# A change to a kernel

A Trainium2 kernel in raw Bass. Each change is traced through the code before it is run; then its result is given, and at the end why.

## The inputs

From the reference program:

~~~python
kernel_name = 'mk_gnn_resnorm_d1_gnn_r8_36cd62'
_drawn_inputs = setup_inputs
def setup_inputs(seed: int=0):
    np.random.seed(seed)
    _w = jnp.asarray
    def _rec_inputs():
        import jax
        import jax.numpy as jnp
        _gk = jax.random.key(seed)
        x = -0.000202 + 1 * jax.random.normal(jax.random.fold_in(_gk, 1), (12500, 128), jnp.float32)
        _s = jax.random.randint(jax.random.fold_in(_gk, 2), (100000,), 0, 12500, jnp.int32)
        _d = jax.random.randint(jax.random.fold_in(_gk, 3), (100000,), 0, 12500, jnp.int32)
        _loop = jnp.arange(12500, dtype=jnp.int32)
        src = jnp.concatenate([_s, _d, _loop])
        dst = jnp.concatenate([_d, _s, _loop])
        _o = jnp.argsort(dst, stable=True)
        src = src[_o]
        dst = dst[_o]
        edge_attr_128 = -4.21973e-05 + 0.999841 * jax.random.normal(jax.random.fold_in(_gk, 11), (212500, 128), jnp.float32)
        return (x, src, dst, edge_attr_128)
    x, src, dst, edge_attr_128 = _rec_inputs()
    def _L0_gnn_setup():
        import jax, jax.numpy as jnp
        import numpy as np
        NUM_HEADS = 8
        BN_EPS = 1e-05
        ATTN_EPS = 1e-06
        key = jax.random.key(seed)
        N, E, D = (6250, 75000, 128)
        ks = jax.random.split(key, 7)
        s = 1.0 / np.sqrt(D).astype(np.float32)
        return {'x': jax.random.normal(ks[0], (N, D), jnp.float32), 'edge_attr': jax.random.normal(ks[1], (E, D), jnp.float32), 'WQ': jax.random.normal(ks[2], (D, D), jnp.float32) * s, 'WK': jax.random.normal(ks[3], (D, D), jnp.float32) * s, 'WV': jax.random.normal(ks[4], (D, D), jnp.float32) * s, 'WE': jax.random.normal(ks[5], (D, D), jnp.float32) * s, 'bn_gamma': jnp.ones((D,), jnp.float32), 'bn_beta': jnp.zeros((D,), jnp.float32), 'edge_index': jax.random.randint(ks[6], (2, E), 0, N, dtype=jnp.int32)}
    _L0_gnn_all = _L0_gnn_setup()
    _L0_gnn_in = {k: v for k, v in _L0_gnn_all.items() if k in ('WQ', 'WK', 'WV', 'WE', 'bn_gamma', 'bn_beta')}
    del _L0_gnn_all
    return {'x': x, 'src': src, 'dst': dst, 'edge_attr_128': edge_attr_128, 'L0_gnn_WQ': _L0_gnn_in['WQ'], 'L0_gnn_WK': _L0_gnn_in['WK'], 'L0_gnn_WV': _L0_gnn_in['WV'], 'L0_gnn_WE': _L0_gnn_in['WE'], 'L0_gnn_bn_gamma': _L0_gnn_in['bn_gamma'], 'L0_gnn_bn_beta': _L0_gnn_in['bn_beta']}
def setup_inputs(seed=0):
    import zlib
    import numpy as np
    out = dict(_drawn_inputs(seed))
    spreads = {'L0_gnn_bn_gamma': (1.0, 0.2), 'L0_gnn_bn_beta': (0.0, 0.1)}
    factors = {}
    for name, (base, spread) in spreads.items():
        noise = np.random.default_rng([zlib.crc32(name.encode()), seed]).standard_normal(out[name].shape)
        drawn = base * np.exp(spread * noise) if base else spread * noise
        out[name] = jnp.asarray(drawn.astype(out[name].dtype))
    for name, factor in factors.items():
        out[name] = (out[name] * factor).astype(out[name].dtype)
    return out
~~~

## The kernel

This version passes the check below. Parts that the changes do not touch are left out, as marked.

~~~python
P = 128
HEADS = 8
TILES = 4
EG = P * TILES
WIN = 42
PARTS = 3
ROWS = WIN * PARTS
# ... lines 8 to 22 stand in the diff
SHIFT = 8
REACH = 640
HALF = 128
FAR = -(1 << 20)
E_REAL = 212500
# ... lines 28 to 30 left out
def build(nc, x, xT, src, dst, dst_rows, first, first_tiles, edgeT, wq, wk, wv, we, gamma, beta, out):
# ... lines 32 to 39 left out
    N, D = out.shape
    NX = xT.shape[1]
    NG = edgeT.shape[0] * QUAD
    NT = NG * TILES
    E = E_REAL
    DH = D // HEADS
    KV = 2 * D
    TURNS = NG // SLOTS
    LAST_TILES = -(-(E - (NG - 1) * EG) // P)
    CHUNKS = -(-N // NB)
    SWEEP = -(-N // (2 * HALF))
    NPAD = SWEEP * 2 * HALF
    LASTB = N - (TURNS - 1) * BLK
    MOST = LASTB // TILES
    ZW = BLK + REACH + WIN
    PIECE = TILES * KV
    ROOM0 = SLOTS - LIFT
# ... lines 57 to 63 stand in the diff
        def bank(name):
            return ctx.enter_context(nc.psum_tensor(name, [P, 512], F32))
        def sem(name):
            return ctx.enter_context(nc.semaphore(name))
        kv_rows = nc.dram_tensor("kv_rows", (N, KV), F32).ap()
        q_rows = nc.dram_tensor("q_rows", (NX, PARTS * D), BF16).ap()
        q_parts = q_rows.rearrange("n (k d) -> (n k) d", k=PARTS)
        rel_rows = nc.dram_tensor("rel_rows", (NG, EG), BF16).ap()
        z_far = nc.dram_tensor("z_far", (HEADS, N), F32).ap()
# ... lines 73 to 75 left out
        agg_ps = [bank(f"agg_ps{b}") for b in range(2)]
        aux_ps = bank("aux_ps")
        msg_ps = [agg_ps[b][:, 0:WIN] for b in range(2)]
        z_ps = [agg_ps[b][0:HEADS, 64:64 + WIN] for b in range(2)]
# ... lines 80 to 86 stand in the diff
        q_ps = [aux_ps, spare_ps]
        yT_ps = [spare_ps] + qe_ps + eh_ps + agg_ps + [aux_ps]
        acc = sb("acc", [P, NPAD])
        ring = sb("ring", [P, SLOTS * PIECE])
        kv = ring[:, :].rearrange("p (s j d) -> p s j d", s=SLOTS, j=TILES)
        ea = sb("ea", [P, EARS, EG])
        src_t = sb("src_t", [P, NT], I32)
        rel_t = sb("rel_t", [P, NT])
        dst_t = rel_t[:, :].bitcast(I32)
        first_t = sb("first_t", [P, NG], I32)
        ident = sb("ident", [P, P])
        centre = sb("centre", [P, P])
        ones = sb("ones", [P, 1])
        iota = sb("iota", [P, HALF])
        iota_i = sb("iota_i", [P, HALF], I32)
        minus_w = sb("minus_w", [P, 1])
        sel0 = sb("sel0", [2 * HEADS, HEADS])
        w_kv = sb("w_kv", [P, KV])
        w_q = sb("w_q", [P, D])
        we_sb = sb("we_sb", [P, D])
        gam = sb("gam", [P, 1])
# ... lines 108 to 111 left out
        inside = sb("inside", [P, 1])
        stray_i = sb("stray_i", [1, 1], I32)
# ... lines 114 to 116 left out
        onehot = sb("onehot", [P, 8, TILES, WIN])
# ... lines 118 to 124 left out
        z_live = sb("z_live", [P, ZW])
# ... lines 126 to 136 left out
        ZP = 80
        zeros = ea[0:ZP, 0:3, :].rearrange("p s e -> p (s e)")[:, 0:HEADS * N // ZP]
# ... lines 139 to 141 left out
        KVB = 8
        TP = NT // P
        dst_r = sb("dst_r", [P, NT], I32)[:, :]
        rel_r = rel_wide[:, :, :].rearrange("p s e -> p (s e)")[:, 0:NT]
        first_r, low_r, high_r, mid_r = (sb(f"{k}_r", [P, TP], I32) for k in ("first", "low", "high", "mid"))
        turn_r, lag_r, end_r = (sb(f"{k}_r", [P, TP]) for k in ("turn", "lag", "end"))
        steps_i = xq[:, BLK - WIN:BLK].bitcast(I32)
        steps = xq[:, BLK - 2 * WIN:BLK - WIN]
        tile_i = xq[:, 0:TP * TURNS].bitcast(I32)
        raw = sb("raw", [P, RAWS, EG])
        MORE = KVB - ROOM0 - RAWS
        more_raw = onehot[:, :, :, :].rearrange("p s j w -> p (s j w)")[:, 0:MORE * EG].rearrange("p (s e) -> p s e", e=EG)
        assert MORE <= AHEAD
        lift_x = [xs[:, :], z_wide[:, :, :].rearrange("p q d -> p (q d)")]
        lift_t = [spare_ps, aux_ps]
# ... lines 157 to 163 stand in the diff
        BANKS = len(yT_ps)
        PAIRS = TURNS // 2
        o_rows = ring[:, (ROOM0 - 2) * PIECE:ROOM0 * PIECE].rearrange("p (s j d) -> p s j d", s=4, j=TILES)
# ... lines 167 to 171 left out
        idx_landed = [sem(f"idx_landed{k}") for k in range(3)]
# ... lines 173 to 176 left out
        proj_low = sem("proj_low")
        proj_high = sem("proj_high")
        kv_stored = [sem(f"kv_stored{s}") for s in range(KVB)]
        setup_step = sem("setup_step")
        inside_done = sem("inside_done")
        inside_sum = sem("inside_sum")
        stray_known = sem("stray_known")
        acc_clear = sem("acc_clear")
        zeros_made = sem("zeros_made")
# ... lines 186 to 191 left out
        q_rem = sem("q_rem")
# ... lines 193 to 203 left out
        rel_made = sem("rel_made")
# ... lines 205 to 219 left out
        fin_x = sem("fin_x")
        fin_z = sem("fin_z")
        z_turned = sem("z_turned")
        z_shifted = sem("z_shifted")
        z_moved = sem("z_moved")
        zr_done = sem("zr_done")
        zw_done = sem("zw_done")
        rT_turned = sem("rT_turned")
        att_done = sem("att_done")
        h_done = sem("h_done")
# ... lines 230 to 247 left out
        st_src, st_dst, st_safe = (sb(f"st_{k}", [P, TILES], I32) for k in ("src", "dst", "safe"))
# ... lines 249 to 256 left out
        late_landed = [sem(f"late_landed{k}") for k in range(PIECES)]
# ... lines 258 to 269 left out
        def strays(eng, before, group_body, after, count_of=NG):
            eng.wait_ge(stray_known, 1)
            count = eng.value_load(stray_i[0:1, 0:1], min_val=0, max_val=E)
            with eng.If(count > 0):
                before()
                with eng.Fori(0, count_of) as g:
                    group_body(g)
                after()
        def group(t, u, k=0):
            return t + (u + k) // SLOTS, (u + k) % SLOTS, t * SLOTS + u + k
        def room_of(s):
            return (s + ROOM0) % SLOTS
# ... lines 282 to 289 left out
        def early(n, count):
            return isinstance(n, int) and n < count
# ... lines 292 to 300 left out
        def stores_into(s):
            return 16 * sum(len(pieces_of(nodes_of(c))) for c in range(s, CHUNKS, KVB))
# ... lines 303 to 314 left out
        def _(sp):
            sp.dma_start(src_t[:, 0:LIFT * TILES], src[:, 0:LIFT * TILES]).then_inc(idx_landed[0], 16)
            for k, w in enumerate((wk, wv)):
                sp.dma_start(w_kv[:, k * D:(k + 1) * D], w).then_inc(w_landed, 16)
            for k, (lo, hi) in enumerate(LOADS):
                sp.dma_start(xT_early[:, lo:hi], xT[:, lo:hi]).then_inc(x_landed[k], 16)
                if k == 1:
                    sp.wait_ge(zeros_made, 1)
                    sp.dma_start(z_far.rearrange("h n -> (h n)").rearrange("(p c) -> p c", p=ZP), zeros).then_inc(z_zeroed, 16)
# ... lines 324 to 330 left out
                if k == 2:
                    sp.dma_start(dst_t, dst).then_inc(ends_landed, 16)
                    sp.dma_start(first_t[:, :], first.rearrange("(a g) -> a g", a=1).to_broadcast([P, NG])).then_inc(ends_landed, 16)
            soon = (LIFT + SOON) * TILES
            sp.dma_start(src_t[:, LIFT * TILES:soon], src[:, LIFT * TILES:soon]).then_inc(idx_landed[1], 16)
# ... lines 336 to 339 left out
            for c in range(CHUNKS):
                s, parts = c % KVB, nodes_of(c)
                sp.wait_ge(proj_low, c + 1)
                sp.wait_ge(proj_high, c + 1)
                for lo, hi in pieces_of(parts):
                    sp.dma_start(rows_of(kv_rows, c)[lo:hi], kv[lo:hi, s, :, :]).then_inc(kv_stored[s], 16)
                if c in Q_STORES:
                    k = Q_STORES[c]
                    sp.wait_ge(q_lo, k + 1)
                    sp.dma_start(q_block(k * BLK), q_st[0:BLK // TILES, k % 2].rearrange("p j k d -> p j (k d)")).then_inc(q_stored, 16)
# ... lines 350 to 356 stand in the diff
                    sp.wait_ge(st_begun, g + 1)
                    sp.dma_start(st_ea, edgeT[ds(quad, 1), :, k * EG:(k + 1) * EG].rearrange("a d e -> (a d) e")).then_inc(st_loaded, 16)
                    for to, ends in ((st_src, src), (st_dst, dst)):
                        sp.dma_start(to[:, :], ends[:, ds(g * TILES, TILES)]).then_inc(st_loaded, 16)
            def store_far():
                sp.wait_ge(st_begun, NG + 1)
# ... lines 363 to 365 left out
            strays(sp, lambda: None, stray_loads, store_far, NG // QUAD)
            sp.wait_ge(inside_done, 1)
# ... lines 368 to 387 left out
            def load_finished_z(t, n0, size):
                sp.wait_ge(z_turned, t)
                sp.dma_start(z_live[HEADS:2 * HEADS, 0:size], z_far[:, ds(n0, size)]).then_inc(fin_z, 16)
# ... lines 391 to 393 left out
            def edge_turn(t):
                turn = t if isinstance(t, int) else None
                for u in range(SLOTS):
                    if u == 0:
                        sp.wait_ge(q_stored, 16 * (t + 2) if turn != TURNS - 1 else 16 * (TURNS + 1))
                        if turn not in (0, TURNS - 1):
                            sp.wait_ge(q_ready, t + 2)
                            sp.dma_start(xq[:, :], xT[:, ds(t * BLK + 2 * BLK, BLK)]).then_inc(xq_landed, 16)
                    if u == 8 and turn != 0:
# ... lines 403 to 408 left out
                    if u == 15 and turn not in (0, TURNS - 1):
                        sp.wait_ge(q_lo, t + 3)
# ... lines 411 to 416 stand in the diff
            edge_turn(TURNS - 1)
            for u in range(PIECES):
                if u == 0:
                    load_finished_z(TURNS, (TURNS - 1) * BLK, LASTB)
                if u == PIECES - 1:
                    load_finished_x(TURNS, (TURNS - 1) * BLK, LASTB)
                sp.wait_ge(agg_ready, NG - SLOTS + u + 1)
                lo, hi = u * PIECE, min(N, (u + 1) * PIECE)
# ... lines 425 to 432 left out
                sp.wait_ge(out_stored[s], 16 * sum(len(out_pieces(k)) for k in range(s, TURNS, 4)))
# ... lines 434 to 440 stand in the diff
            nc.gpsimd.iota(iota_i[:, :], pattern=[[1, HALF]], base=0, channel_multiplier=0).then_inc(consts_made, 1)
            nc.gpsimd.iota(steps_i, pattern=[[-PARTS, WIN]], base=-PARTS, channel_multiplier=1).then_inc(consts_made, 1)
            nc.gpsimd.iota(tile_i.rearrange("p (i w) -> p i w", w=TURNS), pattern=[[1, TP], [-SLOTS * TILES, TURNS]], base=-SLOTS * TILES, channel_multiplier=TP).then_inc(consts_made, 1)
            nc.gpsimd.iota(base_i, pattern=[[BLK, TURNS + 1], [0, SLOTS]], base=-BLK, channel_multiplier=0).then_inc(consts_made, 1)
            def stray_gathers(g):
# ... lines 446 to 454 left out
            def lift(g, landed):
                for j in range(TILES):
                    pool.indirect_dma_start(
                        out=raw_of(g, j), out_offset=None, in_=x,
                        in_offset=bass.IndirectOffsetOnAxis(ap=src_t[:, g * TILES + j:g * TILES + j + 1], axis=0),
                    ).then_inc(landed, 16)
            def strays_over():
                pool.wait_ge(st_begun, NG + 1)
                pool.wait_ge(st_stored, 16)
                for g in range(LIFT):
                    lift(g, st_gathered)
            pool.wait_ge(idx_landed[0], 16)
            for g in range(LIFT):
                if g >= 2:
                    pool.wait_ge(proj_high, PACE[g - 2])
# ... lines 470 to 479 stand in the diff
                    pool.wait_ge(idx_landed[1], 16)
                if n == LIFT + SOON:
                    pool.wait_ge(idx_landed[2], 16)
                if n >= SLOTS:
                    pool.wait_ge(agg_ready, n - SLOTS + 1)
                for j in range(tiles_of(n)):
                    pool.indirect_dma_start(
# ... lines 487 to 496 stand in the diff
                for u in range(k * BLK // PIECE, (k * BLK + size - 1) // PIECE + 1):
# ... lines 498 to 502 left out
                cut = min(max(LIFT * PIECE - k * BLK, 0), size)
                for lo, hi in ((0, cut), (cut, size)):
                    if lo < hi:
                        y_in, x_in = (a.rearrange("d (p j) -> d p j", j=TILES) for a in (y_one[:, k % 4, lo:hi], late(k * BLK + lo, k * BLK + hi)))
                        op = nc.gpsimd.tensor_tensor(by_tile[:, lo // TILES:hi // TILES, :], y_in, x_in, ALU.add)
                op.then_inc(y_done, 1)
        @block.scalar
        def _(act):
# ... lines 511 to 514 left out
            def middle(k, b, rest, parts):
                act.wait_ge(q_rem, k + 1)
                nc.scalar.copy(q_st[0:parts, b, :, 1, :], rest[0:parts]).then_inc(q_mid, 1)
            QP = BLK // TILES
            for c in range(CHUNKS):
                parts = nodes_of(c)
                act.wait_ge(proj_ready, 2 * c + 1)
                if c >= KVB:
                    act.wait_ge(kv_stored[c % KVB], 16 * (c // KVB))
                rows = kv[0:parts, c % KVB, 0:2, :].rearrange("p j d -> p (j d)")
                nc.scalar.copy(rows, proj_ps[c % 3][0][0:parts, :]).then_inc(proj_low, 1)
                if c == 1:
                    for k in range(2):
                        highest(k, k, q_ps[k], QP)
# ... lines 529 to 538 stand in the diff
                nc.scalar.copy(st_xT, aux_ps[:, :]).then_inc(st_copied, 1)
                act.wait_ge(st_clip, g + 1)
                nc.scalar.activation(score[:, 0, :], sclip[:, 1, :], ACT.Exp).then_inc(st_exp, 1)
                act.wait_ge(st_added, (g + 1) * SWEEP)
            strays(act, lambda: None, stray_activations, lambda: act.wait_ge(st_stored, 16))
            act.wait_ge(st_begun, 1)
            def place(t, u, k):
                turn, s, n = group(t, u, k)
                half = s // QUAD % (EARS // QUAD)
                if s % QUAD == 0:
                    act.wait_ge(rel_landed[half], 16 * twice(turn, s))
                if not early(n, 4):
# ... lines 551 to 553 left out
                nc.scalar.activation(ohT[:, s % 4, :], ohT[:, s % 4, :], ACT.Relu, scale=-1.0, bias=ones[0:ROWS, :]).then_inc(ohT_made, 1)
# ... lines 555 to 569 left out
            def lift_copy(g):
                act.wait_ge(lift_turned, g + 1)
                if g >= 2:
                    act.wait_ge(proj_ready, 2 * (CHUNKS + g - 1))
                nc.scalar.copy(lift_x[g % 2], lift_t[g % 2][:, :]).then_inc(lift_copied, 1)
            def lift_keep(g):
                act.wait_ge(proj_ready, 2 * (CHUNKS + g) + 1)
                if room_of(g) < KVB:
                    act.wait_ge(kv_stored[room_of(g)], stores_into(room_of(g)))
                rows = kv[:, room_of(g), 0:2, :].rearrange("p j d -> p (j d)")
                nc.scalar.copy(rows, lift_ps[g % 2][0][:, :]).then_inc(proj_low, 1)
            def late_copy(g):
                act.wait_ge(lift_turned, g + 1)
                act.wait_ge(proj_ready, 2 * (CHUNKS + g - 1))
# ... lines 584 to 589 stand in the diff
                turn = t if isinstance(t, int) else None
                left = SLOTS if turn == TURNS - 1 else 2 * SLOTS
                for u in range(SLOTS):
                    exponent(t, u)
                    if turn == 0 and u + AHEAD < LIFT:
                        late_keep(u + AHEAD)
                    if turn not in (0, TURNS - 1):
                        if u == 3:
                            highest(t + 2, 0, aux_ps, QP)
                        if u == 5:
                            middle(t + 2, 0, rest_ps, QP)
                    if turn != 0:
# ... lines 602 to 656 left out
        def _(pe):
# ... lines 658 to 663 left out
            for c in range(CHUNKS):
                parts = nodes_of(c)
                pe.wait_ge(x_landed[load_of(c)], 16)
                for half in range(2):
                    if c >= 3:
                        pe.wait_ge((proj_low, proj_high)[half], c - 2)
# ... lines 670 to 675 left out
                    for k in range(2):
                        project_q(q_ps[k], xT_early[:, k * BLK:(k + 1) * BLK], BLK)
# ... lines 678 to 688 stand in the diff
                for j in range(TILES):
                    op = pe.transpose(aux_ps[:, j * P:(j + 1) * P], st_x[:, j, :], ident[:, :])
# ... lines 691 to 706 left out
            strays(pe, lambda: None, stray_products, lambda: pe.wait_ge(st_gathered, 16 * TILES * (2 * NG + LIFT)))
# ... lines 708 to 712 left out
            def lift_turn(g):
                pe.wait_ge(kv_landed[room_of(g)], 16 * TILES)
# ... lines 715 to 719 left out
            def lift_project(g):
                pe.wait_ge(lift_copied, g + 1)
                for half in range(2):
                    if g >= 2:
                        pe.wait_ge((proj_low, proj_high)[half], CHUNKS + g - 1)
# ... lines 725 to 732 left out
            pe.wait_ge(proj_low, CHUNKS + AHEAD)
            pe.wait_ge(proj_high, CHUNKS + AHEAD)
            def late_turn(g):
                pe.wait_ge(kv_landed[room_of(g)], 16 * TILES)
                pe.wait_ge(proj_high, CHUNKS + g)
# ... lines 738 to 740 left out
            def late_project(g):
                pe.wait_ge(lift_copied, g + 1)
                for half in range(2):
                    if half == 0:
                        pe.wait_ge(proj_low, CHUNKS + g)
# ... lines 746 to 749 left out
            def spread_q(t, u, k):
                turn, s, n = group(t, u, k)
                pe.wait_ge(win_landed[s % EARS], 16 * twice(turn, s))
# ... lines 753 to 756 left out
            def edge_product(t, u, k):
                turn, s, n = group(t, u, k)
                if s % QUAD == 0:
                    pe.wait_ge(ea_landed[s // QUAD % (EARS // QUAD)], 16 * twice(turn, s))
# ... lines 761 to 787 left out
            def edge_turn(t):
                turn = t if isinstance(t, int) else None
# ... lines 790 to 834 left out
                    last = pe.matmul(yT_ps[k % BANKS][0:size // TILES, j * P:(j + 1) * P], y_sum[:, s, j * (size // TILES):(j + 1) * (size // TILES)], centre[:, :], start=True, stop=True)
                last.then_inc(yT_ready, 1)
# ... lines 837 to 842 stand in the diff
            nc.vector.memset(eps_ln[:, :], LN_EPS)
            dve.wait_ge(consts_made, 5)
            nc.vector.tensor_scalar(centre[:, :], ident[:, :], -1.0 / D, None, ALU.add)
            nc.vector.tensor_tensor(sel0[:, :], ident[0:2 * HEADS, 0:HEADS], ident[0:2 * HEADS, HEADS:2 * HEADS], ALU.add)
            nc.vector.tensor_scalar(steps, steps_i, 0.0, None, ALU.is_ge).then_inc(setup_step, 1)
            dve.wait_ge(setup_step, 1)
            nc.vector.tensor_reduce(minus_w[:, :], steps, AX.X, ALU.add).then_inc(setup_step, 1)
            dve.wait_ge(setup_step, 2)
            nc.vector.tensor_scalar(minus_w[:, :], minus_w[:, :], -1.0, None, ALU.mult)
            nc.vector.tensor_copy(iota[:, :], iota_i[:, :]).then_inc(consts_cast, 1)
            tiles = tile_i.rearrange("p (i w) -> p i w", w=TURNS)
            for k, (reached, count, lag) in enumerate(((kq, turn_r, 0), (q_rest, lag_r, (SLOTS - LAG) * TILES))):
                flags = reached[:, :, :].rearrange("p j d -> p (j d)")[:, 0:TP * TURNS].rearrange("p (i w) -> p i w", w=TURNS)
                nc.vector.tensor_scalar(flags, tiles, float(-lag), None, ALU.is_ge).then_inc(tile_step, 1)
                dve.wait_ge(tile_step, 2 * k + 1)
                nc.vector.tensor_reduce(count[:, :], flags, AX.X, ALU.add).then_inc(tile_step, 1)
            dve.wait_ge(tile_step, 4)
            nc.vector.tensor_scalar(low_r[:, :], lag_r[:, :], float(BLK), float(-BLK), ALU.mult, ALU.add).then_inc(tile_step, 1)
            nc.vector.tensor_scalar(end_r[:, :], turn_r[:, :], float(BLK), float(REACH), ALU.mult, ALU.add).then_inc(tile_step, 1)
            dve.wait_ge(tile_step, 6)
            nc.vector.tensor_scalar(high_r[:, :], end_r[:, :], float(N - WIN), None, ALU.min).then_inc(tile_step, 1)
            dve.wait_ge(wqe_landed, 32)
            nc.vector.tensor_scalar(w_q[:, :], w_q[:, :], DH ** -0.5, None, ALU.mult).then_inc(wq_scaled, 1)
            def remainder(k, b, q, rest, parts):
                dve.wait_ge(q_hi, k + 1)
                whole = q[0:parts, :].rearrange("p (j d) -> p j d", j=TILES)
                nc.vector.tensor_tensor(rest[0:parts], whole, q_st[0:parts, b, :, 0, :], ALU.subtract).then_inc(q_rem, 1)
# ... lines 870 to 872 left out
            def clear(c):
                hi = c * NB + nodes_of(c) * TILES if c < CHUNKS - 1 else NPAD
                nc.vector.memset(acc[:, c * NB:hi], 0.0).then_inc(acc_clear, 1)
            for c in range(CHUNKS):
                parts = nodes_of(c)
                dve.wait_ge(proj_ready, 2 * c + 2)
                if c >= KVB:
                    dve.wait_ge(kv_stored[c % KVB], 16 * (c // KVB))
                rows = kv[0:parts, c % KVB, 2:4, :].rearrange("p j d -> p (j d)")
                nc.vector.tensor_copy(rows, proj_ps[c % 3][1][0:parts, :]).then_inc(proj_high, 1)
                if c == 2:
                    remainder(0, 0, q_ps[0], q_rest, QP)
                    remainder(1, 1, q_ps[1], kq, QP)
# ... lines 886 to 894 stand in the diff
                if c == 6:
                    dve.wait_ge(q_ready, 3)
# ... lines 897 to 900 left out
                if c == 7:
                    dve.wait_ge(ends_landed, 32)
                    nc.vector.tensor_scalar(hi_i, base_i[:, SLOTS:SLOTS + NG], float(REACH), float(N - WIN), ALU.add, ALU.min).then_inc(setup_step, 1)
                    nc.vector.tensor_tensor(mid_i, first_t[:, :], base_i[:, SLOTS - LAG:SLOTS - LAG + NG], ALU.max).then_inc(setup_step, 1)
# ... lines 905 to 915 left out
                if c == 12:
# ... lines 917 to 919 left out
                    wide = first_r[:, :].unsqueeze(2).to_broadcast([P, TP, P])
                    nc.vector.tensor_tensor(rel_r.rearrange("p (i e) -> p i e", e=P), dst_r.rearrange("p (i e) -> p i e", e=P), wide, ALU.subtract).then_inc(rel_made, 1)
# ... lines 922 to 925 left out
                if c == 16:
# ... lines 927 to 936 stand in the diff
            dve.wait_ge(zps_clear, 4)
            dve.wait_ge(acc_clear, CHUNKS)
            def weigh(v_room, room, done):
                v = v_room.rearrange("p j (h d) -> p j h d", d=DH)
                tiles = v_room.shape[1]
                wide = room.rearrange("p (j h) -> p j h", j=tiles).unsqueeze(3).to_broadcast([P, tiles, HEADS, DH])
                nc.vector.tensor_tensor(v, v, wide, ALU.mult).then_inc(done, 1)
            def stray_clear():
                for s in range(KVB):
                    dve.wait_ge(kv_stored[s], stores_into(s))
                for g in range(LIFT):
                    dve.wait_ge(kv_landed[room_of(g)], 16 * TILES)
                nc.vector.memset(st_z, 0.0).then_inc(st_cleared, 1)
                dve.wait_ge(st_cleared, 1)
            def stray_sums(g):
# ... lines 952 to 957 left out
                nc.vector.tensor_tensor(kq[:, :, :], st_kv[:, :, 0:D], eh_ps[1][:, :].rearrange("p (j d) -> p j d", j=TILES), ALU.mult).then_inc(st_step, 1)
                dve.wait_ge(st_step, done + 1)
                nc.vector.tensor_tensor(kq[:, :, :], kq[:, :, :], eh_ps[0][:, :].rearrange("p (j d) -> p j d", j=TILES), ALU.mult).then_inc(st_step, 1)
                dve.wait_ge(st_step, done + 2)
                nc.vector.tensor_reduce(ssum[:, :], kq[:, :, :].rearrange("p j (h d) -> p (j h) d", d=DH), AX.X, ALU.add).then_inc(st_step, 1)
# ... lines 963 to 967 left out
                nc.vector.scalar_tensor_tensor(out=st_in[:, :], in0=rel, scalar=float(WIN), in1=st_low[:, :], op0=ALU.is_lt, op1=ALU.mult).then_inc(st_step, 1)
                nc.vector.tensor_scalar(st_key_hi[:, :], st_dst[:, :], 1.0, None, ALU.add).then_inc(st_step, 1)
                dve.wait_ge(st_step, done + 6)
                nc.vector.tensor_scalar(st_low[:, :], st_in[:, :], -1.0, 1.0, ALU.mult, ALU.add).then_inc(st_step, 1)
                dve.wait_ge(st_step, done + 7)
                nc.vector.tensor_tensor(st_in[:, :], st_key_hi[:, :], st_low[:, :], ALU.mult).then_inc(st_step, 1)
                dve.wait_ge(st_step, done + 8)
                KEYS = 2 * (SWEEP + 1)
                nc.vector.tensor_scalar(st_key[:, :], st_in[:, :], -1.0, None, ALU.add).then_inc(st_keyed, 1)
                nc.vector.tensor_scalar(st_key_hi[:, :], st_in[:, :], -1.0 - HALF, None, ALU.add).then_inc(st_keyed, 1)
                dve.wait_ge(st_exp, g + 1)
                weigh(st_kv[:, :, D:KV], score[:, 0, :], st_keyed)
                def sweep(v):
# ... lines 981 to 993 left out
                    for key in (st_key, st_key_hi):
                        nc.vector.tensor_scalar(key[:, :], key[:, :], -2.0 * HALF, None, ALU.add).then_inc(st_keyed, 1)
# ... lines 996 to 1000 left out
            strays(dve, stray_clear, stray_sums, lambda: dve.wait_ge(st_stored, 16))
# ... lines 1002 to 1009 left out
            def range_of(t, u, k):
                _, _, n = group(t, u, k)
                return dve.value_load(first_t[0:1, ds(n, 1)], min_val=0, max_val=N - WIN)
            def add_range(t, u, k, node):
                turn, s, n = group(t, u, k)
                dve.wait_ge(agg_ready, n + 1)
                if not early(n, 1):
                    dve.wait_ge(agg_added, n)
                place = nc.s_assert_within(node - turn * BLK + (BLK if s < SHIFT else 0), 0, ZW - WIN,
                                           skip_runtime_bounds_check_because="first was bounded on the chip to the blocks of its turn")
                nodes, heads = acc[:, ds(node, WIN)], z_live[0:HEADS, ds(place, WIN)]
                nc.vector.tensor_tensor(nodes, nodes, msg_ps[s % 2], ALU.add)
                nc.vector.tensor_tensor(heads, heads, z_ps[s % 2], ALU.add).then_inc(agg_added, 1)
            def none(width):
                return zero_ps.to_broadcast([HEADS, width])
            def move_z(t):
                dve.wait_ge(agg_added, t * SLOTS + SHIFT)
                dve.wait_ge(z_turned, t + 1)
                dve.wait_ge(z_moved, 3 * t + 2)
                nc.vector.tensor_tensor(z_live[0:HEADS, 0:BLK], z_live[0:HEADS, BLK:2 * BLK], none(BLK), ALU.add).then_inc(z_moved, 1)
                dve.wait_ge(z_moved, 3 * t + 3)
                nc.vector.tensor_tensor(z_live[0:HEADS, BLK:ZW - BLK], z_live[0:HEADS, 2 * BLK:ZW], none(ZW - 2 * BLK), ALU.add).then_inc(z_moved, 1)
                dve.wait_ge(z_moved, 3 * t + 4)
                nc.vector.memset(z_live[0:HEADS, ZW - BLK:ZW], 0.0).then_inc(z_moved, 1)
                dve.wait_ge(z_moved, 3 * t + 5)
            def z_reciprocal(t, parts):
                dve.wait_ge(z_shifted, t)
                nc.vector.reciprocal(z_rec[0:parts, :], z_eps[0:parts, :]).then_inc(zr_done, 1)
            def attend(t, n0, size):
                dve.wait_ge(rT_turned, t)
                m = acc[:, ds(n0, size)]
                nc.vector.tensor_tensor(aux_ps[:, 0:size], m, aux_ps[:, 0:size], ALU.mult).then_inc(att_done, 1)
            def add_x(t, n0, size):
                dve.wait_ge(fin_x, 16 * t)
                dve.wait_ge(att_done, t)
                nc.vector.tensor_tensor(acc[:, ds(n0, size)], aux_ps[:, 0:size], xs[:, 0:size], ALU.add).then_inc(h_done, 1)
            def measure(t, n0, size):
                dve.wait_ge(h_done, t + 1)
# ... lines 1048 to 1053 stand in the diff
                turn = t if isinstance(t, int) else None
                left = SLOTS if turn == TURNS - 1 else 2 * SLOTS
                for u in range(SLOTS):
                    go, s, n = group(t, u)
                    b = s % 2
                    room = room_of(s)
                    if early(n, LIFT):
                        dve.wait_ge(proj_low, CHUNKS + n + 1)
                        dve.wait_ge(proj_high, CHUNKS + n + 1)
# ... lines 1063 to 1068 left out
                    nc.vector.tensor_tensor(rows, kv[:, room, 0:tiles, 0:D], qe, ALU.mult).then_inc(kq_done, 1)
# ... lines 1070 to 1074 left out
                    nc.vector.tensor_tensor(rows, rows, eh, ALU.mult).then_inc(prod_done, 1)
                    dve.wait_ge(prod_done, n + 1)
                    sums = tiles * HEADS
                    nc.vector.tensor_reduce(ssum[:, 0:sums], rows.rearrange("p j (h d) -> p (j h) d", d=DH), AX.X, ALU.add).then_inc(ssum_done, 1)
                    dve.wait_ge(ssum_done, n + 1)
                    nc.vector.tensor_scalar(sclip[:, b, 0:sums], ssum[:, 0:sums], -5.0, 5.0, ALU.max, ALU.min).then_inc(clip_done, 1)
                    if not early(n, 2):
                        add_range(t, u, -2, node)
                    if u + 3 < left:
                        one_hot(t, u, 3, b)
                    dve.wait_ge(exp_done, n + 1)
                    weigh(kv[:, room, 0:tiles, D:KV], score_ps[b][:, 0:sums], msg_done)
                    if turn == 0 and u + AHEAD < LIFT:
                        late_keep(u + AHEAD)
                    if turn == 0 and u == SHIFT + 1:
                        dve.wait_ge(proj_high, CHUNKS + LIFT)
                        nc.vector.memset(zero_ps, 0.0).then_inc(z_moved, 1)
                    if turn not in (0, TURNS - 1):
                        if u == 4:
                            remainder(t + 2, 0, aux_ps, rest_ps, QP)
                        if u == 6:
                            lowest(t + 2, 0, rest_ps, QP)
                    if u == SHIFT + 1:
                        move_z(t)
                    if turn != 0:
# ... lines 1100 to 1106 left out
            for g in range(AHEAD):
                dve.wait_ge(proj_ready, 2 * (CHUNKS + g) + 2)
                if room_of(g) < KVB:
                    dve.wait_ge(kv_stored[room_of(g)], stores_into(room_of(g)))
                rows = kv[:, room_of(g), 2:4, :].rearrange("p j d -> p (j d)")
                nc.vector.tensor_copy(rows, lift_ps[g % 2][1][:, :]).then_inc(proj_high, 1)
            dve.wait_ge(lift_copied, AHEAD)
            dve.wait_ge(z_moved, 1)
            for u in range(3):
                one_hot(0, u, 0, 0)
            edge_turn(0)
            with dve.Fori(1, TURNS - 1) as t:
                edge_turn(t)
# ... lines 1120 to 1123 left out
            dve.wait_ge(agg_added, NG)
            z_reciprocal(TURNS, LASTB // TILES)
            attend(TURNS, (TURNS - 1) * BLK, LASTB)
            add_x(TURNS, (TURNS - 1) * BLK, LASTB)
            measure(TURNS, (TURNS - 1) * BLK, LASTB)
# ... lines 1129 to 1131 left out
            nc.vector.tensor_scalar(bn[:, 5:6], bn[:, 0:1], -1.0, None, ALU.mult).then_inc(bn_step, 1)
# ... lines 1133 to 1136 left out
            nc.vector.tensor_tensor(bn[:, 4:5], bn[:, 3:4], gam[:, :], ALU.mult).then_inc(bn_step, 1)
            dve.wait_ge(bn_step, 4)
            nc.vector.tensor_scalar(bn[:, 6:7], bn[:, 4:5], bn[:, 5:6], bet[:, :], ALU.mult, ALU.add).then_inc(bn_step, 1)
            def y_variance(k):
                i, half, parts = k // 2, k % 2 * TILES, size_of(k) // TILES
                dve.wait_ge(ysq_done, k + 1)
                nc.vector.tensor_reduce(ysq[0:parts, i % 2, half:half + TILES], y_sq[k % 2][0:parts, :].rearrange("p (j d) -> p j d", j=TILES), AX.X, ALU.add).then_inc(yvar_done, 1)
# ... lines 1144 to 1146 left out
            def normalise(k):
# ... lines 1148 to 1152 left out
                nc.vector.tensor_tensor(o_rows[0:parts, s], yT_ps[k % BANKS][0:parts, :].rearrange("p (j d) -> p j d", j=TILES), wide, ALU.mult).then_inc(o_done, 1)
            def add_first(k):
# ... lines 1155 to 1158 left out
                nc.vector.tensor_tensor(y_sum[:, k, 0:BLK].rearrange("d (j p) -> d p j", j=TILES), y_in, x_in, ALU.add).then_inc(y_first, 1)
# ... lines 1160 to 1174 left out
def kernel(**inputs):
# ... lines 1176 to 1179 left out
    x, src, dst, edge = (np.asarray(inputs[k]) for k in ("x", "src", "dst", "edge_attr_128"))
# ... lines 1181 to 1209 left out
~~~

## The check

Each version is built for the chip and then run in the instruction-level simulator with its race detector on. The run must end, and the outputs must be finite and agree with the reference within bounds. A version can fail by a data race, a semaphore race, a deadlock, NaN or inf, wrong values, a read of memory that it has not written, or a refusal by the build. The simulator fills memory that was never written with NaN and refuses most reads of bytes that still belong to an earlier tile.

## Change 1, to the kernel above

~~~diff
--- before.py
+++ after.py
@@ -8,15 +8,15 @@
 SLOTS = 16
 EARS = 8
 QUAD = 4
-HEAD = 1
-LIFT = 12
+HEAD = 0
+LIFT = 13
 AHEAD = 2
 SOON = 32
-RAWS = 2
-Q_STORES = {4: 0, 5: 1, 14: 2}
+RAWS = 3
+Q_STORES = {4: 0, 5: 1, 20: 2}
 FIRST = 2
 IDLE = {13: 18, 14: 6, 15: 16}
-PACE = (2, 3, 5, 7, 8, 10, 12, 15, 17, 19)
+PACE = (1, 2, 3, 5, 6, 8, 10, 12, 14, 16, 18)
 NB = 512
 BLK = 480
 LAG = 5
@@ -57,7 +57,7 @@
     PIECES = -(-N // PIECE)
     LOADS = [(0, 512), (512, 1024), (1024, 2048), (2048, 4096), (4096, 6144), (6144, 8192), (8192, 10240), (10240, N)]
     assert D == P and SLOTS % EARS == 0 and EARS % QUAD == 0 and NG % SLOTS == 0 and ROWS <= P and NT == src.shape[1] and LASTB <= NB and (N - (CHUNKS - 1) * NB) % TILES == 0
-    assert REACH + WIN <= 2 * BLK and NX == (TURNS + 1) * BLK and 0 < PIECES - LIFT < ROOM0 - 1 and LASTB % TILES == 0
+    assert REACH + WIN <= 2 * BLK and NX == (TURNS + 1) * BLK and 0 <= PIECES - LIFT < ROOM0 - 1 and LASTB % TILES == 0
     with ExitStack() as ctx:
         def sb(name, shape, dt=F32):
             return ctx.enter_context(nc.sbuf_tensor(name, shape, dt))
@@ -80,7 +80,7 @@
         zT_ps = aux_ps[:, BLK:BLK + TILES * HEADS]
         places_ps = [agg_ps[b][:, 256:256 + WIN] for b in range(2)]
         zero_ps = spare_ps[0:HEADS, 0:1]
-        in_ps = agg_ps[0][0:1, 320:321]
+        in_ps = aux_ps[0:1, 0:1]
         rest_ps = aux_ps[0:BLK // TILES, :].rearrange("p (j d) -> p j d", j=TILES)
         score_ps = [qe_ps[b][:, 0:TILES * HEADS] for b in range(2)]
         proj_ps = [agg_ps, qe_ps, eh_ps]
@@ -157,7 +157,7 @@
         lift_ps = [qe_ps, eh_ps]
         late_ps = [aux_ps, spare_ps]
         x_low = ring[:, ROOM0 * PIECE:SLOTS * PIECE]
-        x_high = ring[:, 0:(PIECES - LIFT) * PIECE]
+        x_high = ring[:, 0:max(PIECES - LIFT, 1) * PIECE]
         y_one = ea[:, 0:4, :]
         y_sum = ea[:, 4:8, :]
         y_sq = [z_wide[:, :, :].rearrange("p q d -> p (q d)"), kq[:, :, :].rearrange("p j d -> p (j d)")]
@@ -350,7 +350,6 @@
                 if c == 16:
                     sp.wait_ge(rel_made, 1)
                     sp.dma_start(rel_rows.rearrange("g e -> (g e)").rearrange("(p c) -> p c", p=P), rel_r).then_inc(rel_stored, 16)
-            sp.dma_start(src_t[:, soon:NT], src[:, soon:NT]).then_inc(idx_landed[2], 16)
             def stray_loads(quad):
                 for k in range(QUAD):
                     g = quad * QUAD + k
@@ -411,6 +410,7 @@
                         sp.dma_start(q_block(t * BLK + 2 * BLK), q_st[0:BLK // TILES, 0].rearrange("p j k d -> p j (k d)")).then_inc(q_stored, 16)
             sp.wait_ge(rel_stored, 16)
             edge_turn(0)
+            sp.dma_start(src_t[:, soon:NT], src[:, soon:NT]).then_inc(idx_landed[2], 16)
             sp.wait_ge(z_zeroed, 16)
             with sp.Fori(1, TURNS - 1) as t:
                 edge_turn(t)
@@ -434,7 +434,6 @@
         @block.gpsimd
         def _(pool):
             nc.gpsimd.memset(ident[:, :], 0.0).then_inc(ident_zero, 1)
-            nc.gpsimd.memset(zeros, 0.0).then_inc(zeros_made, 1)
             pool.wait_ge(ident_zero, 1)
             nc.gpsimd.affine_select(out=ident[:, :], in_=ident[:, :], compare_op=ALU.not_equal, fill=1.0, base=0,
                                     pattern=[[-1, P]], channel_multiplier=1).then_inc(consts_made, 1)
@@ -470,10 +469,9 @@
                 if room_of(g) == SLOTS - 2:
                     pool.wait_ge(setup_step, 5)
                 lift(g, kv_landed[room_of(g)])
-            pool.wait_ge(rel_made, 1)
-            nc.gpsimd.memset(z_live[0:HEADS, :], 0.0).then_inc(z_moved, 1)
-            for s in range(KVB):
-                pool.wait_ge(kv_stored[s], stores_into(s))
+            def table_stored():
+                for s in range(KVB):
+                    pool.wait_ge(kv_stored[s], stores_into(s))
             def gather(n):
                 s = room_of(n % SLOTS)
                 if n == LIFT:
@@ -487,10 +485,9 @@
                         out=kv[:, s, j, :], out_offset=None, in_=kv_rows,
                         in_offset=bass.IndirectOffsetOnAxis(ap=src_t[:, n * TILES + j:n * TILES + j + 1], axis=0),
                     ).then_inc(kv_landed[s], 16)
-            for n in range(LIFT, LIFT + HEAD):
-                gather(n)
-            strays(pool, lambda: None, stray_gathers, strays_over)
-            for n in range(LIFT + HEAD, NG):
+            strays(pool, table_stored, stray_gathers, strays_over)
+            table_stored()
+            for n in range(LIFT, NG):
                 gather(n)
             for k in range(FIRST, TURNS):
                 size = size_of(k)
@@ -529,10 +526,10 @@
                 if c == 2:
                     middle(0, 0, q_rest, QP)
                     middle(1, 1, kq, QP)
-                if c == 9:
+                if c == 14:
                     act.wait_ge(q_stored, 32)
                     highest(2, 0, aux_ps, QP)
-                if c == 11:
+                if c == 16:
                     middle(2, 0, q_rest, QP)
             def stray_activations(g):
                 act.wait_ge(st_turned, g + 1)
@@ -584,6 +581,8 @@
                 nc.scalar.copy(lift_x[g % 2], spare_ps[:, :]).then_inc(lift_copied, 1)
             def late_keep(g):
                 act.wait_ge(proj_ready, 2 * (CHUNKS + g) + 1)
+                if room_of(g) < KVB:
+                    act.wait_ge(kv_stored[room_of(g)], stores_into(room_of(g)))
                 rows = kv[:, room_of(g), 0:2, :].rearrange("p j d -> p (j d)")
                 nc.scalar.copy(rows, late_ps[0][:, :]).then_inc(proj_low, 1)
             def edge_turn(t):
@@ -678,11 +677,12 @@
                 if c == 4:
                     pe.wait_ge(q_rem, 1)
                     project_q(aux_ps, xT_early[:, 2 * BLK:3 * BLK], BLK)
+                if c == 20:
+                    pe.wait_ge(inside_done, 1)
+                    pe.wait_ge(q_rem, 3)
+                    pe.matmul(in_ps, ones[:, :], inside[:, :], start=True, stop=True).then_inc(inside_sum, 1)
             pe.wait_ge(proj_low, CHUNKS)
             pe.wait_ge(proj_high, CHUNKS)
-            pe.wait_ge(inside_done, 1)
-            pe.wait_ge(q_rem, 3)
-            pe.matmul(in_ps, ones[:, :], inside[:, :], start=True, stop=True).then_inc(inside_sum, 1)
             def stray_products(g):
                 pe.wait_ge(st_loaded, 48 * (g + 1))
                 pe.wait_ge(st_gathered, 16 * 2 * TILES * (g + 1))
@@ -837,6 +837,7 @@
         @block.vector
         def _(dve):
             QP = BLK // TILES
+            nc.vector.memset(zeros, 0.0).then_inc(zeros_made, 1)
             nc.vector.memset(ones[:, :], 1.0)
             nc.vector.memset(eps_attn[:, :], ATTN_EPS)
             nc.vector.memset(eps_bn[:, :], BN_EPS)
@@ -886,9 +887,9 @@
                 if c == 3:
                     lowest(0, 0, q_rest, QP)
                     lowest(1, 1, kq, QP)
-                if c == 10:
+                if c == 15:
                     remainder(2, 0, aux_ps, q_rest, QP)
-                if c == 12:
+                if c == 17:
                     lowest(2, 0, q_rest, QP)
                 if c == 2:
                     dve.wait_ge(q_ready, 2)
@@ -927,10 +928,15 @@
                     dve.wait_ge(setup_step, 7)
                     nc.vector.scalar_tensor_tensor(out=both, in0=rel_t[:, :], scalar=float(WIN), in1=low,
                                                    op0=ALU.is_lt, op1=ALU.mult, accum_out=inside[:, :]).then_inc(inside_done, 1)
+                if c == 21:
+                    dve.wait_ge(inside_sum, 1)
+                    nc.vector.tensor_scalar(stray_i[:, :], in_ps, -1.0, float(E), ALU.mult, ALU.add).then_inc(stray_known, 1)
+                if c == 18:
+                    nc.vector.memset(z_live[0:HEADS, :], 0.0).then_inc(z_moved, 1)
             clear(CHUNKS - 2)
             clear(CHUNKS - 1)
-            dve.wait_ge(inside_sum, 1)
-            nc.vector.tensor_scalar(stray_i[:, :], in_ps, -1.0, float(E), ALU.mult, ALU.add).then_inc(stray_known, 1)
+            dve.wait_ge(proj_low, CHUNKS)
+            dve.wait_ge(proj_high, CHUNKS)
             for b in range(2):
                 nc.vector.memset(z_ps[b], 0.0).then_inc(zps_clear, 1)
                 nc.vector.tensor_copy(places_ps[b], iota[:, 0:WIN]).then_inc(zps_clear, 1)
@@ -1048,6 +1054,8 @@
                 nc.vector.bn_stats(hstat[:, ds(t - 1, 1), :].rearrange("p a s -> p (a s)"), acc[:, ds(n0, size)]).then_inc(hstat_done, 1)
             def late_keep(g):
                 dve.wait_ge(proj_ready, 2 * (CHUNKS + g) + 2)
+                if room_of(g) < KVB:
+                    dve.wait_ge(kv_stored[room_of(g)], stores_into(room_of(g)))
                 rows = kv[:, room_of(g), 2:4, :].rearrange("p j d -> p (j d)")
                 nc.vector.tensor_copy(rows, late_ps[1][:, :]).then_inc(proj_high, 1)
             def edge_turn(t):
~~~

### Trace

1. The hunks in order.
   - Constants: HEAD 1 to 0, LIFT 12 to 13, RAWS 2 to 3, `Q_STORES` {14:2} to {20:2}, PACE 10 to 11 entries.
   - The assert allows PIECES - LIFT = 0.
   - `in_ps` moves from agg_ps[0] to aux_ps[0:1, 0:1].
   - `x_high` gets at least one piece.
   - SP: the tail load of src_t (idx_landed[2]) moves behind `edge_turn(0)`.
   - Pool: loses the `zeros` memset, the z_live memset and its rel_made wait. The kv_stored waits become `table_stored`, and HEAD's gather goes.
   - ACT: highest/middle of q block 2 move to c 14/16. `late_keep` gains kv_stored waits.
   - PE: the `in_ps` matmul moves to c == 20.
   - DVE: gains the `zeros` memset first. remainder/lowest move to c 15/17, z_live memset to c 18, stray_i to c 21. proj_low/proj_high waits precede the zps writes, and `late_keep` gains kv_stored waits.

2. Sizes. N = 12500, CHUNKS = 25, PIECE = 1024, PIECES = 13, NG = 416, TURNS = 26, LASTB = 500. ROOM0 = 3. The assert reads 0 <= 0 < 2, true. MORE = 8 - 3 - 3 = 2, AHEAD = 2, true. more_raw takes 1024 of onehot's 1344 floats. `raw` grows by 2 KiB per partition; the whole SBUF total cannot be formed from the printed lines.

3. Lifts. room_of(g) = g + 3, so g = 0..12 take rooms 3..15. Rooms below KVB = 8 are g = 0..4, five groups, and 3 + 2 raw buffers are five. The body of `raw_of` is left out. PACE is indexed g - 2 = 0..10, eleven entries, in bounds. Room 14 is now g = 11 and still meets the setup_step 5 wait. Rooms 9, 13, 14 and 15 are released one proj_high earlier than before (6, 14, 16, 18). Does room 15 overlap the c == 16 work? proj_high 18 is the copy of c = 17, queued behind that work on DVE. Any aliases of rooms 13 to 15 other than `x_low` are left out.

4. Late pieces. x_low spans ring 3072..16384, 13 pieces. Piece u = 12 lands in room 15, group 412, and SP waits agg_ready 400 + 12 + 1 = 413. In the Pool tail, cut = min(13312 - 480k, size): at k = 25 that is min(1312, 500) = 500, so (cut, size) is empty and `op` exists from the first part. o_rows is rooms 1 and 2, namely 2048 floats = 4 x 4 x 128. Those rooms serve s = 14 and 15, finished by agg_added NG.

5. zeros. DVE's first instruction writes ea[0:80, 0:3]; SP waits `zeros_made` 1 before the DMA. One increment remains. consts_made still collects affine_select plus four iotas = 5. This closes.

6. Could q block 2 deadlock? PE projects it to aux_ps at c = 4. ACT c = 14 waits q_stored 32, supplied by SP after chunks 4 and 5. DVE c = 15 waits q_hi 3. ACT c = 16 waits q_rem 3. DVE c = 17 follows q_mid and raises q_lo to 3. SP at c = 20 waits proj_high 21, past DVE's c = 17, then q_lo 3. Each wait points to an earlier chunk. With eight staging rooms, c = 17 needs kv_stored[1] at 32, i.e. chunks 1 and 9, independent of c = 20. No cycle. q_rest now lives through c 15..17 across the `inside` work at c 16; the storage of `both`, `low` and q_rest is in omitted lines, so nothing printed shows an overlap.

7. The in_ps bank. PE writes aux_ps at c = 20 after q_rem 3, so ACT's highest (q_hi 3) and DVE's remainder reads are complete. inside_done comes from DVE's c = 16, which needs proj_ready only to 34, so PE at 20 is not circular. DVE c = 21 waits inside_sum, reads aux_ps[0,0] and raises stray_known. The next PE use of aux_ps is in strays or the lifts, after PE's own wait on stray_known. The chunk projections after c = 20 use agg, qe and eh only. The Trainium skill's PSUM page makes any two engines in one bank and quadrant a collision; here each pair has a semaphore. The operand is fp32 and 4-byte aligned. Closed.

8. stray_known formerly implied all 25 chunks were evacuated. Who relied on it? DVE writes z_ps and places_ps in agg_ps; chunk 24 uses agg_ps (24 % 3 = 0). The new waits proj_low 25 and proj_high 25 replace it. PE still waits both counts before strays. SP has waited proj_low/high 25 for its stores. ACT has run its own copies. Pool calls `table_stored` either in the branch or directly after it, before gather(13). That gather writes room 0 and reads kv_rows, both covered by kv_stored: rooms' stores have fully landed.

9. late_keep. g = 2, 3, 4 write rooms 5, 6, 7. These rooms were store sources. ACT and DVE each wait kv_stored[room] at stores_into(room) before the copy. Both engines have these waits. AHEAD's g = 0, 1 keep theirs. SP's stores all precede its edge loop, so the counts arrive.

10. Is z_live cleared before use? DVE c = 18 memsets it and raises z_moved to 1. The old Pool wait was rel_made 1, made on DVE at c = 12, earlier in the same strict queue. DVE waits z_moved 1 before turn 0. The zero_ps memset makes it 2, and move_z(0) waits agg_added 8, z_turned 1 and z_moved 2. The counts agree, with one fewer incrementing engine.

11. src_t tail. soon = (13 + 32) * 4 = 180. Pool first needs column 180 at n = 45, where it waits idx_landed[2]. SP issues this DMA after `edge_turn(0)`, whose printed waits are q_stored 32 and items of turn 0, groups to 15. Gathers to n = 44 use earlier columns; n = 44 waits agg_ready 29. So can SP turn 0 need group 45? SP's turn 0 loads groups 0 to 15 only, and the ears are eight groups deep, so its waits are for earlier groups. No cycle. Columns 0:52 and 52:180 were loaded by idx_landed[0] and [1]; the load ranges are disjoint.

12. Stray branch. Pool's table_stored precedes the stray gathers; PE's final count uses LIFT = 13, matching strays_over's 13 lifts. DVE's stray_clear waits all thirteen kv_landed rooms. HEAD's removed gather leaves no printed waiter: gather(13), (14), (15) are rooms 0, 1, 2, each its first landing there.

13. Weighing. No printed line gives a fault on every schedule. The riskiest new access is the in_ps matmul into aux_ps amid the projections, closed by `pe.wait_ge(q_rem, 3)` before it and stray_known after it. The remaining risk is hidden aliasing of q_rest over c 15..17 and of ring rooms released earlier, which would be a data race. The forecast is a pass.

Verdict before the run: it passes the check (chance of passing: 73 in 100).

### Result

The version deadlocked.

~~~text
DeadlockException: Deadlock detected!
simulate(): machine quiescent with 33 timeline(s) still parked — deadlock:
  core 0 I-10365: parked on SemWait { wait: SyncWait { sync_type: semaphore, id: 120, ant_name: Some("proj_high"), wait_mode: sem_ge_imm, wait_value: Some(38), wait_reg: None }, receive_overhead_ns: 7 }
  core 0 I-12356: parked on SemWait { wait: SyncWait { sync_type: semaphore, id: 180, ant_name: Some("ohT_squared"), wait_mode: sem_ge_reg, wait_value: None, wait_reg: Some("SP_tmp_540") }, receive_overhead_ns: 0 }
  core 0 I-1951: parked on SemWait { wait: SyncWait { sync_type: semaphore, id: 191, ant_name: Some("agg_ready"), wait_mode: sem_ge_imm, wait_value: Some(11), wait_reg: None }, receive_overhead_ns: 8 }
  core 0 I-7390: parked on SemWait { wait: SyncWait { sync_type: semaphore, id: 187, ant_name: Some("clip_done"), wait_mode: sem_ge_imm, wait_value: Some(11), wait_reg: None }, receive_overhead_ns: 8 }
[cut]
~~~

## Trying a fix

The message shows a wait for `proj_high` 38, which is CHUNKS + LIFT = 25 + 13. DVE makes that wait in turn 0 at u == SHIFT + 1 = 9, before `memset(zero_ps)`. Its `late_keep(u + AHEAD)` has then reached g = 11, hence 37. The 38th increment is DVE's own `late_keep(12)` at u = 10. `LIFT = 13` set this off; with 12, `late_keep(11)` supplied the last count. ACT's `clip_done` 11 fits a DVE stopped after ten clips. Lowering the count would let late group 12 overwrite `zero_ps`, which lies in `spare_ps`. With SHIFT kept at 8, delaying `move_z` is no cure: `add_range` for group 8 at u = 10 needs the shifted z and precedes `late_keep(12)`. The zero must leave `spare_ps`. `inside` is free SBUF once `inside_sum` has been awaited, and costs no space.

~~~diff
--- before.py
+++ after.py
@@ -80,5 +80,4 @@
         zT_ps = aux_ps[:, BLK:BLK + TILES * HEADS]
         places_ps = [agg_ps[b][:, 256:256 + WIN] for b in range(2)]
-        zero_ps = spare_ps[0:HEADS, 0:1]
         in_ps = aux_ps[0:1, 0:1]
         rest_ps = aux_ps[0:BLK // TILES, :].rearrange("p (j d) -> p j d", j=TILES)
@@ -111,4 +110,5 @@
         eps_ln = sb("eps_ln", [P, 1])
         inside = sb("inside", [P, 1])
+        zero_at = inside[0:HEADS, 0:1]
         stray_i = sb("stray_i", [1, 1], I32)
         q_win = sb("q_win", [ROWS, EARS, D], BF16)
@@ -1028,5 +1028,5 @@
                 nc.vector.tensor_tensor(heads, heads, z_ps[s % 2], ALU.add).then_inc(agg_added, 1)
             def none(width):
-                return zero_ps.to_broadcast([HEADS, width])
+                return zero_at.to_broadcast([HEADS, width])
             def move_z(t):
                 dve.wait_ge(agg_added, t * SLOTS + SHIFT)
@@ -1096,6 +1096,5 @@
                         late_keep(u + AHEAD)
                     if turn == 0 and u == SHIFT + 1:
-                        dve.wait_ge(proj_high, CHUNKS + LIFT)
-                        nc.vector.memset(zero_ps, 0.0).then_inc(z_moved, 1)
+                        nc.vector.memset(zero_at, 0.0).then_inc(z_moved, 1)
                     if turn not in (0, TURNS - 1):
                         if u == 4:
~~~

DVE no longer waits for its own later copy, and no late group can write the zero. The memset of `inside` follows PE's read through `inside_sum`, and `z_moved` still reaches 2 before `move_z(0)` reads it. Both inputs of the shift start at partition 0. Remaining risks are a left-out user of `zero_ps` or `inside`, and left-out turn 0 work that likely assumed the late groups end by u = 9. Those second faults keep the chance moderate. Chance of passing: 72 in 100.

The patched version passed the check.

The run confirms that the deadlock is gone and that the left-out lines bear the move to `inside`; the patched version was not run on a chip. It cures the fault: the wait protected only a zero in `spare_ps`. It gives up that PSUM operand, so both inputs of the z shift are now in SBUF. "The zero must leave `spare_ps`" is too strong: with the printed order of the loop and SHIFT = 8 kept, only turn 0's shift needs that, since the late groups no longer write `spare_ps` once `late_keep(12)` has run.

## Why change 1 failed

A wait that an engine makes on its own increments can pass only if they stand earlier in its queue. This comes from the code: the printed increments of `proj_high` are all DVE's, in program order. Before the change LIFT - AHEAD was 10, so the last late copy stood at u = 9, directly before the wait at SHIFT + 1. The wait passes as long as LIFT is at most AHEAD + SHIFT + 2, which is 12, and no printed assert checks this bound. The Trainium skill's page "Debugging Trainium Hangs" names unsatisfiable semaphore waits as a cause of hangs, so a chip would hang too (not run).

The trace in hindsight. Step 10 went wrong. It wrote "The zero_ps memset makes it 2, and move_z(0) waits agg_added 8, z_turned 1 and z_moved 2. The counts agree". It counted `z_moved` but took for granted that the memset is reached. The line before it, `dve.wait_ge(proj_high, CHUNKS + LIFT)`, was never quoted or evaluated, though LIFT is in the first hunk.

Step 9 handled `late_keep` for g = 2, 3, 4 only, checking the room waits. It did not run the loop to its last trip, although `turn == 0 and u + AHEAD < LIFT` is printed beside `turn == 0 and u == SHIFT + 1`.

Step 13's claim that no printed line gives a fault on every schedule is therefore false. The worry ranked there, `q_rest` and the ring rooms, is not what the message reports, and the patched version passed with both left as the change had them.

To carry over. When a count such as LIFT grows, evaluate every wait whose value contains it against the increments that can arrive at that trip. The waiting engine's own increments count only if they stand earlier in its queue, and another engine's only if they do not depend on anything behind the wait. Look first where the wait's position is fixed by a different constant such as SHIFT.
